# A change to a kernel

A Trainium2 kernel in raw Bass. Each change is traced through the code before it is run; then its result is given, and at the end why.

## The inputs

The reference program's inputs, by name, type and shape:

~~~text
r_dense_features: float32 [512, 128]
ids: int32 [512, 26]
tbl_0: float32 [125000, 128]
tbl_1: float32 [1250, 128]
tbl_2: float32 [1250, 128]
tbl_3: float32 [12500, 128]
tbl_4: float32 [1250, 128]
tbl_5: float32 [12500, 128]
tbl_6: float32 [12500, 128]
tbl_7: float32 [1000, 128]
tbl_8: float32 [1250, 128]
tbl_9: float32 [1250, 128]
tbl_10: float32 [12500, 128]
tbl_11: float32 [1250, 128]
tbl_12: float32 [12500, 128]
tbl_13: float32 [12500, 128]
tbl_14: float32 [1000, 128]
tbl_15: float32 [12500, 128]
tbl_16: float32 [1250, 128]
tbl_17: float32 [1000, 128]
tbl_18: float32 [1250, 128]
tbl_19: float32 [1000, 128]
tbl_20: float32 [1000, 128]
tbl_21: float32 [12500, 128]
tbl_22: float32 [1000, 128]
tbl_23: float32 [1000, 128]
tbl_24: float32 [1000, 128]
tbl_25: float32 [1000, 128]
W_top1: float32 [607, 512]
b_top1: float32 [512]
W_top2: float32 [512, 256]
b_top2: float32 [256]
W_top3: float32 [256, 1]
~~~

## The kernel

This version passes the check below.

~~~python
import concourse.bass as bass
from concourse import mybir
from contextlib import ExitStack
BATCH = 512
D = 128
P = 128
ROWS = [125000, 1250, 1250, 12500, 1250, 12500, 12500, 1000, 1250, 1250, 12500, 1250, 12500,
        12500, 1000, 12500, 1250, 1000, 1250, 1000, 1000, 12500, 1000, 1000, 1000, 1000]
NUM_SPARSE = len(ROWS)
F = NUM_SPARSE + 1
H1, H2 = 512, 256
NT = BATCH // P
ONE_HOT = [7, 14, 17, 19, 20, 22, 23]
GATHERED = [i for i in range(NUM_SPARSE) if i not in ONE_HOT]
ORDER = [0] + [i + 1 for i in ONE_HOT + GATHERED]
G0 = 1 + len(ONE_HOT)
KR = 125
CHUNKS = [ROWS[i] // KR for i in ONE_HOT]
MAXC = max(CHUNKS)
KINDS = sorted(set(CHUNKS))
GROUPS = [GATHERED[i:i + 4] for i in range(0, len(GATHERED), 4)]
NG = len(GATHERED)
DURING_L1, DURING_L2, AFTER_L3 = (0, 1), (2, 3), range(4, len(GROUPS))
Q = 32
SLOTS = 7
SLOT_ROWS = [sum(1 + SLOTS * j + c < F for j in range(4)) * Q for c in range(SLOTS)]
HALF = 16
TABLE_RING = 3
SPLIT_RING = 3
OH_RING = 8
def pair_rows():
    row = D
    for a in range(F):
        for b in range(a + 1, F):
            f, g = sorted((ORDER.index(a), ORDER.index(b)))
            yield Q * ((g - 1) // SLOTS) + f, (g - 1) % SLOTS, row
            row += 1
def dlrm_tower(nc, dense_t, idx_dram, oh_ids, tables, w_pairs, w_dense, b1_dram, w2_dram, b2_dram, w3_dram, out):
    fp32 = mybir.dt.float32
    f32r = mybir.dt.float32r
    i32 = mybir.dt.int32
    ALU = mybir.AluOpType
    ACT = mybir.ActivationFunctionType
    ctx = ExitStack()
    with ctx:
        def sb(name, shape, dt=fp32):
            return ctx.enter_context(nc.sbuf_tensor(name, shape, dt))
        def sem(name):
            return ctx.enter_context(nc.semaphore(name))
        idx = sb("idx", [P, NT, NUM_SPARSE], i32)
        rows = sb("rows", [P, NT, NG, D])
        table = sb("table", [P, TABLE_RING, MAXC * D])
        table_hi = sb("table_hi", [P, SPLIT_RING, MAXC * D], f32r)
        table_lo = sb("table_lo", [P, SPLIT_RING, MAXC * D], f32r)
        ids_all = sb("ids_all", [P, TABLE_RING, BATCH], i32)
        ids_f = sb("ids_f", [P, 2, BATCH])
        square = sb("square", [P, BATCH])
        one = sb("one", [P, 1])
        one_hot = sb("one_hot", [P, OH_RING, BATCH], f32r)
        row_no_i = sb("row_no_i", [P, len(KINDS), MAXC], i32)
        minus_row_no = sb("minus_row_no", [P, len(KINDS)])
        row_no = sb("row_no", [P, len(KINDS), MAXC])
        ident = sb("ident", [P, P])
        e_t = sb("e_t", [D, BATCH, Q])
        dense = sb("dense", [D, BATCH])
        z = sb("z", [P, SLOTS, P])
        wp = sb("wp", [P, SLOTS, H1])
        wd = sb("wd", [P, H1])
        w2 = sb("w2", [P, H1 // P, H2])
        w3 = sb("w3", [P, H2 // P])
        b1 = sb("b1", [P, H1 // P])
        b2 = sb("b2", [P, H2 // P])
        h1 = sb("h1", [P, H1 // P, P])
        h2 = sb("h2", [P, H2 // P, P])
        y = table[0:1, 0, 0:BATCH]
        ps = ctx.enter_context(nc.psum_tensor("ps", [P, 8 * 512], fp32))
        bank = ps[:, :].rearrange("p (k n) -> p k n", k=8)
        gram = ps[:, :].rearrange("p (t n) -> p t n", n=P)
        idx_in = sem("idx_in")
        dense_in = sem("dense_in")
        ids_in = [sem(f"ids_in{i}") for i in range(TABLE_RING)]
        table_in = [[sem(f"table_in{i}_{h}") for h in range(2)] for i in range(TABLE_RING)]
        w_in = sem("w_in")
        wd_in = sem("wd_in")
        rows_in = [[sem(f"rows_in{t}_{q}") for q in range(len(GROUPS))] for t in range(NT)]
        cleared = sem("cleared")
        ident_ready = sem("ident_ready")
        iota_ready = sem("iota_ready")
        row_no_ready = sem("row_no_ready")
        pad_ready = sem("pad_ready")
        dense_ready = sem("dense_ready")
        wd_ready = sem("wd_ready")
        hi_ready = sem("hi_ready")
        lo_ready = sem("lo_ready")
        ids_f_ready = sem("ids_f_ready")
        squared = sem("squared")
        one_hot_dve = sem("one_hot_dve")
        one_hot_act = sem("one_hot_act")
        one_hot_used = sem("one_hot_used")
        transposed = sem("transposed")
        table_kept = sem("table_kept")
        kept_act = sem("kept_act")
        kept_dve = sem("kept_dve")
        gram_done = sem("gram_done")
        z_act = sem("z_act")
        z_dve = sem("z_dve")
        h1_done = sem("h1_done")
        h1_act = sem("h1_act")
        h1_dve = sem("h1_dve")
        h2_done = sem("h2_done")
        h2_act = sem("h2_act")
        h2_dve = sem("h2_dve")
        y_done = sem("y_done")
        y_kept = sem("y_kept")
        stored = sem("stored")
        def half_cols(k, h):
            middle = CHUNKS[k] // 2 * D
            return slice(0, middle) if h == 0 else slice(middle, CHUNKS[k] * D)
        def wait_groups(eng, n):
            eng.wait_ge(kept_act, (n + 1) // 2)
            if n >= 2:
                eng.wait_ge(kept_dve, n // 2)
        def group_places(t, q):
            f = G0 + 4 * q
            return e_t[:, t * P:(t + 1) * P, f:f + len(GROUPS[q])].rearrange("p b f -> p f b")
        def group_bank(t, q):
            n = (t * len(GROUPS) + q) % 2
            return bank[:, 4 + n, 0:P * len(GROUPS[q])].rearrange("p (f b) -> p f b", b=P)
        def take_interactions(copy, t, h, quarters):
            for s in quarters:
                b0 = 4 * HALF * h + s
                for j in range(4):
                    n = min(SLOTS, F - 1 - SLOTS * j)
                    g0 = F * s + 1 + SLOTS * j
                    last = copy(z[Q * j:Q * (j + 1), 0:n, b0:b0 + 4 * HALF - 3:4].rearrange("p c t -> p t c"),
                                gram[Q * s:Q * (s + 1), HALF * h:HALF * (h + 1), g0:g0 + n])
            return last
        block = ctx.enter_context(nc.Block())
        @block.sync
        def _(sp):
            sp.dma_start(idx[:], idx_dram).then_inc(idx_in, 16)
            for k, f in enumerate(ONE_HOT):
                slot = k % TABLE_RING
                src = tables[f].rearrange("(p c) d -> p (c d)", p=KR)
                if k >= TABLE_RING:
                    sp.wait_ge(ids_f_ready, k - TABLE_RING + 1)
                sp.dma_start(ids_all[:, slot, :], oh_ids[k:k + 1, :].partition_broadcast(P)).then_inc(ids_in[slot], 16)
                if k >= TABLE_RING:
                    sp.wait_ge(hi_ready, 2 * (k - TABLE_RING + 1))
                    sp.wait_ge(lo_ready, 2 * (k - TABLE_RING + 1))
                for h in range(2):
                    cols = half_cols(k, h)
                    sp.dma_start(table[0:112, slot, cols], src[0:112, cols]).then_inc(table_in[slot][h], 16)
                    sp.dma_start(table[112:KR, slot, cols], src[112:KR, cols]).then_inc(table_in[slot][h], 16)
                if k == 0:
                    sp.dma_start(dense[:], dense_t).then_inc(dense_in, 16)
            sp.dma_start(wd[:], w_dense[:, 0, :]).then_inc(wd_in, 16)
            sp.dma_start(h1[:].rearrange("p n b -> p (n b)"), w_dense[:, 1, :]).then_inc(wd_in, 16)
            sp.dma_start(wp[:], w_pairs).then_inc(w_in, 16)
            sp.dma_start(w2[:], w2_dram).then_inc(w_in, 16)
            sp.dma_start(w3[:], w3_dram).then_inc(w_in, 16)
            sp.dma_start(b1[:], b1_dram).then_inc(w_in, 16)
            sp.dma_start(b2[:], b2_dram).then_inc(w_in, 16)
            sp.wait_ge(y_kept, NT)
            sp.dma_start(out, y).then_inc(stored, 16)
            sp.wait_ge(stored, 16)
        @block.gpsimd
        def _(pool):
            for i, c in enumerate(KINDS):
                nc.gpsimd.iota(row_no_i[:, i, 0:c], pattern=[[1, c]], base=0, channel_multiplier=c
                               ).then_inc(iota_ready, 1)
            nc.gpsimd.memset(ident[:], 0.0).then_inc(cleared, 1)
            pool.wait_ge(cleared, 1)
            nc.gpsimd.affine_select(out=ident[:], in_=ident[:], compare_op=ALU.not_equal, fill=1.0, base=0,
                                    pattern=[[-1, P]], channel_multiplier=1).then_inc(ident_ready, 1)
            pool.wait_ge(idx_in, 16)
            for t in range(NT):
                for n, f in enumerate(GATHERED):
                    nc.gpsimd.indirect_dma_start(
                        out=rows[:, t, n, :], out_offset=None, in_=tables[f],
                        in_offset=bass.IndirectOffsetOnAxis(ap=idx[:, t, f:f + 1], axis=0),
                    ).then_inc(rows_in[t][n // 4], 16)
        @block.vector
        def _(dve):
            nc.vector.memset(e_t[:, :, F:Q], 0.0).then_inc(pad_ready, 1)
            dve.wait_ge(iota_ready, len(KINDS))
            for i, c in enumerate(KINDS):
                nc.vector.tensor_copy(row_no[:, i, 0:c], row_no_i[:, i, 0:c]).then_inc(row_no_ready, 1)
                nc.vector.tensor_scalar(minus_row_no[:, i:i + 1], row_no_i[:, i, c - 1:c], -1.0, None, ALU.mult
                                        ).then_inc(row_no_ready, 1)
            nc.vector.memset(one[:], 1.0).then_inc(row_no_ready, 1)
            dve.wait_ge(row_no_ready, 2 * len(KINDS) + 1)
            for k in range(len(ONE_HOT)):
                kind = KINDS.index(CHUNKS[k])
                for c in range(CHUNKS[k] - 1):
                    if c in (0, CHUNKS[k] // 2):
                        h = int(c > 0)
                        cols = half_cols(k, h)
                        dve.wait_ge(hi_ready, 2 * k + h + 1)
                        if k >= SPLIT_RING:
                            dve.wait_ge(one_hot_used, sum(CHUNKS[:k - SPLIT_RING + 1]))
                        nc.vector.tensor_tensor(table_lo[0:KR, k % SPLIT_RING, cols],
                                                table[0:KR, k % TABLE_RING, cols],
                                                table_hi[0:KR, k % SPLIT_RING, cols].bitcast(fp32), ALU.subtract
                                                ).then_inc(lo_ready, 1)
                        if c == 0:
                            dve.wait_ge(ids_f_ready, k + 1)
                    n = sum(CHUNKS[:k]) + c
                    if n >= OH_RING:
                        dve.wait_ge(one_hot_used, n - OH_RING + 1)
                    nc.vector.tensor_scalar(one_hot[0:KR, n % OH_RING, :], ids_f[0:KR, k % 2, :],
                                            row_no[0:KR, kind, c:c + 1], None, ALU.is_equal
                                            ).then_inc(one_hot_dve, 1)
            dve.wait_ge(wd_in, 32)
            nc.vector.tensor_tensor(wd[:], wd[:], h1[:].rearrange("p n b -> p (n b)"), ALU.add).then_inc(wd_ready, 1)
            def keep_groups(t, qs):
                for q in qs:
                    n = t * len(GROUPS) + q
                    if n % 2:
                        dve.wait_ge(transposed, n + 1)
                        nc.vector.tensor_copy(group_places(t, q), group_bank(t, q)).then_inc(kept_dve, 1)
            keep_groups(0, range(len(GROUPS)))
            for t in range(NT):
                for h in range(2):
                    dve.wait_ge(gram_done, 2 * t + h + 1)
                    take_interactions(nc.vector.tensor_copy, t, h, (0, 1)).then_inc(z_dve, 1)
                if t == 0:
                    dve.wait_ge(w_in, 16 * 5)
                for n in (1, 3):
                    dve.wait_ge(h1_done, 4 * t + n + 1)
                    nc.vector.tensor_scalar(h1[:, n, :], bank[:, n, 0:P], b1[:, n:n + 1], 0.0, ALU.add, ALU.max
                                            ).then_inc(h1_dve, 1)
                if t < NT - 1:
                    keep_groups(t + 1, DURING_L1)
                dve.wait_ge(h2_done, 2 * t + 2)
                nc.vector.tensor_scalar(h2[:, 1, :], bank[:, 7, 0:P], b2[:, 1:2], 0.0, ALU.add, ALU.max
                                        ).then_inc(h2_dve, 1)
                if t < NT - 1:
                    keep_groups(t + 1, DURING_L2)
                    keep_groups(t + 1, AFTER_L3)
        @block.scalar
        def _(act):
            def keep_table(k):
                act.wait_ge(one_hot_used, sum(CHUNKS[:k + 1]))
                nc.scalar.copy(e_t[:, :, 1 + k], bank[:, 4 + k % 2, :]).then_inc(table_kept, 1)
            def split(k):
                slot = k % TABLE_RING
                act.wait_ge(ids_in[slot], 16 * (k // TABLE_RING + 1))
                if k >= 2:
                    act.wait_ge(one_hot_dve, sum(c - 1 for c in CHUNKS[:k - 1]))
                    act.wait_ge(one_hot_act, k - 1)
                nc.scalar.copy(ids_f[:, k % 2, :], ids_all[:, slot, :]).then_inc(ids_f_ready, 1)
                for h in range(2):
                    cols = half_cols(k, h)
                    act.wait_ge(table_in[slot][h], 32 * (k // TABLE_RING + 1))
                    if k >= SPLIT_RING:
                        act.wait_ge(one_hot_used, sum(CHUNKS[:k - SPLIT_RING + 1]))
                    nc.scalar.copy(table_hi[0:KR, k % SPLIT_RING, cols], table[0:KR, slot, cols]).then_inc(hi_ready, 1)
            split(0)
            for k in range(len(ONE_HOT)):
                if k + 1 < len(ONE_HOT):
                    split(k + 1)
                if k == 0:
                    act.wait_ge(dense_in, 16)
                    nc.scalar.copy(e_t[:, :, 0], dense[:]).then_inc(dense_ready, 1)
                    act.wait_ge(row_no_ready, 2 * len(KINDS) + 1)
                kind = KINDS.index(CHUNKS[k])
                n = sum(CHUNKS[:k + 1]) - 1
                act.wait_ge(ids_f_ready, k + 1)
                if k:
                    act.wait_ge(one_hot_act, k)
                nc.scalar.activation(square[0:KR, :], ids_f[0:KR, k % 2, :], ACT.Square,
                                     bias=minus_row_no[0:KR, kind:kind + 1]).then_inc(squared, 1)
                act.wait_ge(squared, k + 1)
                if n >= OH_RING:
                    act.wait_ge(one_hot_used, n - OH_RING + 1)
                nc.scalar.activation(one_hot[0:KR, n % OH_RING, :], square[0:KR, :], ACT.Relu,
                                     bias=one[0:KR, :], scale=-2.0).then_inc(one_hot_act, 1)
                if k >= 1:
                    keep_table(k - 1)
            keep_table(len(ONE_HOT) - 1)
            def keep_groups(t, qs):
                for q in qs:
                    n = t * len(GROUPS) + q
                    if n % 2 == 0:
                        act.wait_ge(transposed, n + 1)
                        nc.scalar.copy(group_places(t, q), group_bank(t, q)).then_inc(kept_act, 1)
            keep_groups(0, range(len(GROUPS)))
            for t in range(NT):
                for h in range(2):
                    act.wait_ge(gram_done, 2 * t + h + 1)
                    take_interactions(nc.scalar.copy, t, h, (2, 3)).then_inc(z_act, 1)
                if t == 0:
                    act.wait_ge(w_in, 16 * 5)
                for n in (0, 2):
                    act.wait_ge(h1_done, 4 * t + n + 1)
                    nc.scalar.activation(h1[:, n, :], bank[:, n, 0:P], ACT.Relu, bias=b1[:, n:n + 1]
                                         ).then_inc(h1_act, 1)
                if t < NT - 1:
                    keep_groups(t + 1, DURING_L1)
                act.wait_ge(h2_done, 2 * t + 1)
                nc.scalar.activation(h2[:, 0, :], bank[:, 6, 0:P], ACT.Relu, bias=b2[:, 0:1]).then_inc(h2_act, 1)
                if t < NT - 1:
                    keep_groups(t + 1, DURING_L2)
                act.wait_ge(y_done, t + 1)
                nc.scalar.copy(y[:, t * P:(t + 1) * P], bank[0:1, 6, P:2 * P]).then_inc(y_kept, 1)
                if t < NT - 1:
                    keep_groups(t + 1, AFTER_L3)
        @block.tensor
        def _(pe):
            n = 0
            for k in range(len(ONE_HOT)):
                if k >= 2:
                    pe.wait_ge(table_kept, k - 1)
                for c in range(CHUNKS[k]):
                    if c in (0, CHUNKS[k] // 2):
                        pe.wait_ge(hi_ready, 2 * k + int(c > 0) + 1)
                        pe.wait_ge(lo_ready, 2 * k + int(c > 0) + 1)
                    if c < CHUNKS[k] - 1:
                        pe.wait_ge(one_hot_dve, n - k + 1)
                    else:
                        pe.wait_ge(one_hot_act, k + 1)
                    rows_c = slice(c * D, (c + 1) * D)
                    nc.tensor.matmul(bank[:, 4 + k % 2, :], table_hi[0:KR, k % SPLIT_RING, rows_c],
                                     one_hot[0:KR, n % OH_RING, :], start=c == 0, stop=False)
                    nc.tensor.matmul(bank[:, 4 + k % 2, :], table_lo[0:KR, k % SPLIT_RING, rows_c],
                                     one_hot[0:KR, n % OH_RING, :], start=False, stop=c == CHUNKS[k] - 1
                                     ).then_inc(one_hot_used, 1)
                    n += 1
            pe.wait_ge(ident_ready, 1)
            pe.wait_ge(table_kept, len(ONE_HOT))
            def transpose_groups(t, qs):
                for q in qs:
                    n = t * len(GROUPS) + q
                    pe.wait_ge(rows_in[t][q], 16 * len(GROUPS[q]))
                    if n >= 2:
                        wait_groups(pe, n - 1)
                    for i in range(len(GROUPS[q])):
                        last = nc.tensor.transpose(group_bank(t, q)[:, i, :], rows[:, t, 4 * q + i, :], ident[:])
                    last.then_inc(transposed, 1)
            transpose_groups(0, range(len(GROUPS)))
            for t in range(NT):
                wait_groups(pe, (t + 1) * len(GROUPS))
                if t == 0:
                    pe.wait_ge(pad_ready, 1)
                    pe.wait_ge(dense_ready, 1)
                for g in range(P // 4):
                    if g == HALF and t:
                        pe.wait_ge(y_kept, t)
                    four = slice(t * P + 4 * g, t * P + 4 * g + 4)
                    last = nc.tensor.matmul(gram[:, g, 0:4 * F], e_t[:, four, :].rearrange("p s f -> p (s f)"),
                                            e_t[:, four, 0:F], start=True, stop=True)
                    if g % HALF == HALF - 1:
                        last.then_inc(gram_done, 1)
                cols = slice(t * P, (t + 1) * P)
                if t == 0:
                    pe.wait_ge(wd_ready, 1)
                    pe.wait_ge(w_in, 16 * 5)
                pe.wait_ge(z_act, 2 * t + 1)
                pe.wait_ge(z_dve, 2 * t + 1)
                for n in range(H1 // P):
                    nc.tensor.matmul(bank[:, n, 0:P], wd[:, n * P:(n + 1) * P], dense[:, cols], start=True, stop=False)
                pe.wait_ge(z_act, 2 * t + 2)
                pe.wait_ge(z_dve, 2 * t + 2)
                for n in range(H1 // P):
                    out_cols = slice(n * P, (n + 1) * P)
                    for c in range(SLOTS):
                        k = SLOT_ROWS[c]
                        last = nc.tensor.matmul(bank[:, n, 0:P], wp[0:k, c, out_cols], z[0:k, c, :],
                                                start=False, stop=c == SLOTS - 1)
                    last.then_inc(h1_done, 1)
                if t < NT - 1:
                    transpose_groups(t + 1, DURING_L1)
                for m in range(H2 // P):
                    for n in range(H1 // P):
                        if m == 0:
                            if n % 2 == 0:
                                pe.wait_ge(h1_act, 2 * t + n // 2 + 1)
                            else:
                                pe.wait_ge(h1_dve, 2 * t + n // 2 + 1)
                        last = nc.tensor.matmul(bank[:, 6 + m, 0:P], w2[:, n, m * P:(m + 1) * P], h1[:, n, :],
                                                start=n == 0, stop=n == H1 // P - 1)
                    last.then_inc(h2_done, 1)
                if t < NT - 1:
                    transpose_groups(t + 1, DURING_L2)
                pe.wait_ge(h2_act, t + 1)
                nc.tensor.matmul(bank[0:1, 6, P:2 * P], w3[:, 0:1], h2[:, 0, :], start=True, stop=False)
                pe.wait_ge(h2_dve, t + 1)
                nc.tensor.matmul(bank[0:1, 6, P:2 * P], w3[:, 1:2], h2[:, 1, :], start=False, stop=True
                                 ).then_inc(y_done, 1)
                if t < NT - 1:
                    transpose_groups(t + 1, AFTER_L3)
def kernel(**inputs):
    import numpy as np
    import concourse.bacc as bacc
    from concourse.bass_utils import run_bass_kernel_spmd
    ids = np.asarray(inputs["ids"])
    w1 = np.asarray(inputs["W_top1"])
    pairs = D + F * (F - 1) // 2
    w_pairs = np.zeros((P, SLOTS, H1), w1.dtype)
    for p, c, row in pair_rows():
        w_pairs[p, c] = w1[row]
    laid_out = {
        "dense_t": np.asarray(inputs["r_dense_features"]).T,
        "idx": ids.reshape(NT, P, NUM_SPARSE).transpose(1, 0, 2),
        "oh_ids": ids.T[ONE_HOT],
        "w_pairs": w_pairs,
        "w_dense": np.stack([w1[0:D], w1[pairs:pairs + D]], axis=1),
        "b1": np.asarray(inputs["b_top1"]).reshape(H1 // P, P).T,
        "w2": np.asarray(inputs["W_top2"]).reshape(H1 // P, P, H2).transpose(1, 0, 2),
        "b2": np.asarray(inputs["b_top2"]).reshape(H2 // P, P).T,
        "w3": np.asarray(inputs["W_top3"]).reshape(H2 // P, P).T,
    }
    laid_out.update({f"tbl_{i}": inputs[f"tbl_{i}"] for i in range(NUM_SPARSE)})
    nc = bacc.Bacc("TRN2", target_bir_lowering=False, num_devices=1)
    arrays, dram = {}, {}
    for name, a in laid_out.items():
        a = np.ascontiguousarray(a)
        arrays[f"in_{name}"] = a
        dram[name] = nc.dram_tensor(f"in_{name}", a.shape, mybir.dt.from_np(a.dtype), kind="ExternalInput").ap()
    out = nc.dram_tensor("out_y", (1, BATCH), mybir.dt.float32, kind="ExternalOutput").ap()
    dlrm_tower(nc, dram["dense_t"], dram["idx"], dram["oh_ids"], [dram[f"tbl_{i}"] for i in range(NUM_SPARSE)],
               dram["w_pairs"], dram["w_dense"], dram["b1"], dram["w2"], dram["b2"], dram["w3"], out)
    result = run_bass_kernel_spmd(nc, [arrays], core_ids=[0])
    return result.results[0]["out_y"].reshape(BATCH, 1)
~~~

## The check

Each version is built for the chip and then run in the instruction-level simulator with its race detector on. The run must end, and the outputs must be finite and agree with the reference within bounds. A version can fail by a data race, a semaphore race, a deadlock, NaN or inf, wrong values, a read of memory that it has not written, or a refusal by the build. The simulator fills memory that was never written with NaN and refuses most reads of bytes that still belong to an earlier tile.

## Change 1, to the kernel above

~~~diff
--- before.py
+++ after.py
@@ -20,14 +20,17 @@
 KINDS = sorted(set(CHUNKS))
 GROUPS = [GATHERED[i:i + 4] for i in range(0, len(GATHERED), 4)]
 NG = len(GATHERED)
-DURING_L1, DURING_L2, AFTER_L3 = (0, 1), (2, 3), range(4, len(GROUPS))
+AFTER_QUARTER = [[0], [1], [2], range(3, len(GROUPS))]
+SPLIT_AFTER = [[0, 1], [2], [3], [4], [5], [6], [7], []]
 Q = 32
 SLOTS = 7
-SLOT_ROWS = [sum(1 + SLOTS * j + c < F for j in range(4)) * Q for c in range(SLOTS)]
-HALF = 16
+NQ = 4
+QS = P // NQ
+PAIR = 2 * P
+PARTS = SLOTS + 1
 TABLE_RING = 3
 SPLIT_RING = 3
-OH_RING = 8
+OH_RING = 4
 def pair_rows():
     row = D
     for a in range(F):
@@ -35,7 +38,7 @@
             f, g = sorted((ORDER.index(a), ORDER.index(b)))
             yield Q * ((g - 1) // SLOTS) + f, (g - 1) % SLOTS, row
             row += 1
-def dlrm_tower(nc, dense_t, idx_dram, oh_ids, tables, w_pairs, w_dense, b1_dram, w2_dram, b2_dram, w3_dram, out):
+def dlrm_tower(nc, dense_t, idx_dram, oh_ids, tables, w1_dram, wb_dram, b1_dram, w2_dram, b2_dram, w3_dram, out):
     fp32 = mybir.dt.float32
     f32r = mybir.dt.float32r
     i32 = mybir.dt.int32
@@ -48,8 +51,10 @@
         def sem(name):
             return ctx.enter_context(nc.semaphore(name))
         idx = sb("idx", [P, NT, NUM_SPARSE], i32)
-        rows = sb("rows", [P, NT, NG, D])
-        table = sb("table", [P, TABLE_RING, MAXC * D])
+        rows = sb("rows", [P, 2, NG, D])
+        space = sb("space", [P, PARTS * H1])
+        table = space[:, 0:TABLE_RING * MAXC * D].rearrange("p (r n) -> p r n", r=TABLE_RING)
+        w1 = space[:, :].rearrange("p (c n) -> p c n", c=PARTS)
         table_hi = sb("table_hi", [P, SPLIT_RING, MAXC * D], f32r)
         table_lo = sb("table_lo", [P, SPLIT_RING, MAXC * D], f32r)
         ids_all = sb("ids_all", [P, TABLE_RING, BATCH], i32)
@@ -63,33 +68,43 @@
         ident = sb("ident", [P, P])
         e_t = sb("e_t", [D, BATCH, Q])
         dense = sb("dense", [D, BATCH])
+        dense_hi = sb("dense_hi", [D, BATCH], f32r)
+        dense_lo = sb("dense_lo", [D, BATCH], f32r)
         z = sb("z", [P, SLOTS, P])
-        wp = sb("wp", [P, SLOTS, H1])
-        wd = sb("wd", [P, H1])
+        z_hi = sb("z_hi", [P, SLOTS, PAIR], f32r)
+        z_lo = sb("z_lo", [P, SLOTS, PAIR], f32r)
+        w1_hi = sb("w1_hi", [P, PARTS, H1], f32r)
+        w1_lo = sb("w1_lo", [P, PARTS, H1], f32r)
         w2 = sb("w2", [P, H1 // P, H2])
         w3 = sb("w3", [P, H2 // P])
         b1 = sb("b1", [P, H1 // P])
         b2 = sb("b2", [P, H2 // P])
-        h1 = sb("h1", [P, H1 // P, P])
-        h2 = sb("h2", [P, H2 // P, P])
-        y = table[0:1, 0, 0:BATCH]
+        h1 = sb("h1", [P, H1 // P, PAIR])
+        h2 = square[:, :].rearrange("p (m b) -> p m b", m=H2 // P)
+        y = ids_f[0:1, 0, :]
         ps = ctx.enter_context(nc.psum_tensor("ps", [P, 8 * 512], fp32))
         bank = ps[:, :].rearrange("p (k n) -> p k n", k=8)
-        gram = ps[:, :].rearrange("p (t n) -> p t n", n=P)
+        gram = ps[:, :].rearrange("p (k t n) -> p k t n", k=4, n=P)
+        l1_bank = [4, 5, 0, 1]
         idx_in = sem("idx_in")
         dense_in = sem("dense_in")
         ids_in = [sem(f"ids_in{i}") for i in range(TABLE_RING)]
         table_in = [[sem(f"table_in{i}_{h}") for h in range(2)] for i in range(TABLE_RING)]
         w_in = sem("w_in")
-        wd_in = sem("wd_in")
+        w1_in = sem("w1_in")
         rows_in = [[sem(f"rows_in{t}_{q}") for q in range(len(GROUPS))] for t in range(NT)]
         cleared = sem("cleared")
         ident_ready = sem("ident_ready")
         iota_ready = sem("iota_ready")
         row_no_ready = sem("row_no_ready")
         pad_ready = sem("pad_ready")
+        z_cleared = sem("z_cleared")
         dense_ready = sem("dense_ready")
-        wd_ready = sem("wd_ready")
+        dense_hi_ready = sem("dense_hi_ready")
+        dense_lo_ready = sem("dense_lo_ready")
+        w1_summed = sem("w1_summed")
+        w1_hi_ready = sem("w1_hi_ready")
+        w1_lo_ready = sem("w1_lo_ready")
         hi_ready = sem("hi_ready")
         lo_ready = sem("lo_ready")
         ids_f_ready = sem("ids_f_ready")
@@ -104,6 +119,8 @@
         gram_done = sem("gram_done")
         z_act = sem("z_act")
         z_dve = sem("z_dve")
+        z_hi_ready = sem("z_hi_ready")
+        z_lo_ready = sem("z_lo_ready")
         h1_done = sem("h1_done")
         h1_act = sem("h1_act")
         h1_dve = sem("h1_dve")
@@ -125,16 +142,20 @@
             return e_t[:, t * P:(t + 1) * P, f:f + len(GROUPS[q])].rearrange("p b f -> p f b")
         def group_bank(t, q):
             n = (t * len(GROUPS) + q) % 2
-            return bank[:, 4 + n, 0:P * len(GROUPS[q])].rearrange("p (f b) -> p f b", b=P)
-        def take_interactions(copy, t, h, quarters):
-            for s in quarters:
-                b0 = 4 * HALF * h + s
+            return bank[:, 6 + n, 0:P * len(GROUPS[q])].rearrange("p (f b) -> p f b", b=P)
+        def take_interactions(copy, t, q, quadrants):
+            two_banks = gram[:, (t % 2 * NQ + q) % 3, :, :]
+            for s in quadrants:
+                b0 = QS * q + s
                 for j in range(4):
                     n = min(SLOTS, F - 1 - SLOTS * j)
                     g0 = F * s + 1 + SLOTS * j
-                    last = copy(z[Q * j:Q * (j + 1), 0:n, b0:b0 + 4 * HALF - 3:4].rearrange("p c t -> p t c"),
-                                gram[Q * s:Q * (s + 1), HALF * h:HALF * (h + 1), g0:g0 + n])
+                    last = copy(z[Q * j:Q * (j + 1), 0:n, b0:b0 + QS - 3:4].rearrange("p c t -> p t c"),
+                                two_banks[Q * s:Q * (s + 1), :, g0:g0 + n])
             return last
+        def z_cols(t, q):
+            b0 = QS * q
+            return slice(b0, b0 + QS), slice(t % 2 * P + b0, t % 2 * P + b0 + QS)
         block = ctx.enter_context(nc.Block())
         @block.sync
         def _(sp):
@@ -154,14 +175,15 @@
                     sp.dma_start(table[112:KR, slot, cols], src[112:KR, cols]).then_inc(table_in[slot][h], 16)
                 if k == 0:
                     sp.dma_start(dense[:], dense_t).then_inc(dense_in, 16)
-            sp.dma_start(wd[:], w_dense[:, 0, :]).then_inc(wd_in, 16)
-            sp.dma_start(h1[:].rearrange("p n b -> p (n b)"), w_dense[:, 1, :]).then_inc(wd_in, 16)
-            sp.dma_start(wp[:], w_pairs).then_inc(w_in, 16)
             sp.dma_start(w2[:], w2_dram).then_inc(w_in, 16)
             sp.dma_start(w3[:], w3_dram).then_inc(w_in, 16)
             sp.dma_start(b1[:], b1_dram).then_inc(w_in, 16)
             sp.dma_start(b2[:], b2_dram).then_inc(w_in, 16)
-            sp.wait_ge(y_kept, NT)
+            sp.wait_ge(hi_ready, 2 * len(ONE_HOT))
+            sp.wait_ge(lo_ready, 2 * len(ONE_HOT))
+            sp.dma_start(space[:], w1_dram).then_inc(w1_in, 16)
+            sp.dma_start(h1[:, 0:2, :].rearrange("p n b -> p (n b)"), wb_dram).then_inc(w1_in, 16)
+            sp.wait_ge(y_kept, NT // 2)
             sp.dma_start(out, y).then_inc(stored, 16)
             sp.wait_ge(stored, 16)
         @block.gpsimd
@@ -176,13 +198,16 @@
             pool.wait_ge(idx_in, 16)
             for t in range(NT):
                 for n, f in enumerate(GATHERED):
+                    if t >= 2 and n % 4 == 0:
+                        pool.wait_ge(transposed, (t - 2) * len(GROUPS) + n // 4 + 1)
                     nc.gpsimd.indirect_dma_start(
-                        out=rows[:, t, n, :], out_offset=None, in_=tables[f],
+                        out=rows[:, t % 2, n, :], out_offset=None, in_=tables[f],
                         in_offset=bass.IndirectOffsetOnAxis(ap=idx[:, t, f:f + 1], axis=0),
                     ).then_inc(rows_in[t][n // 4], 16)
         @block.vector
         def _(dve):
             nc.vector.memset(e_t[:, :, F:Q], 0.0).then_inc(pad_ready, 1)
+            nc.vector.memset(z[3 * Q:P, F - 1 - 3 * SLOTS:SLOTS, :], 0.0).then_inc(z_cleared, 1)
             dve.wait_ge(iota_ready, len(KINDS))
             for i, c in enumerate(KINDS):
                 nc.vector.tensor_copy(row_no[:, i, 0:c], row_no_i[:, i, 0:c]).then_inc(row_no_ready, 1)
@@ -211,8 +236,9 @@
                     nc.vector.tensor_scalar(one_hot[0:KR, n % OH_RING, :], ids_f[0:KR, k % 2, :],
                                             row_no[0:KR, kind, c:c + 1], None, ALU.is_equal
                                             ).then_inc(one_hot_dve, 1)
-            dve.wait_ge(wd_in, 32)
-            nc.vector.tensor_tensor(wd[:], wd[:], h1[:].rearrange("p n b -> p (n b)"), ALU.add).then_inc(wd_ready, 1)
+            dve.wait_ge(dense_hi_ready, 1)
+            nc.vector.tensor_tensor(dense_lo[:], dense[:], dense_hi[:].bitcast(fp32), ALU.subtract
+                                    ).then_inc(dense_lo_ready, 1)
             def keep_groups(t, qs):
                 for q in qs:
                     n = t * len(GROUPS) + q
@@ -220,29 +246,44 @@
                         dve.wait_ge(transposed, n + 1)
                         nc.vector.tensor_copy(group_places(t, q), group_bank(t, q)).then_inc(kept_dve, 1)
             keep_groups(0, range(len(GROUPS)))
+            dve.wait_ge(w1_in, 32)
+            nc.vector.tensor_tensor(w1[:, SLOTS, :], w1[:, SLOTS, :], h1[:, 0:2, :].rearrange("p n b -> p (n b)"),
+                                    ALU.add).then_inc(w1_summed, 1)
             for t in range(NT):
-                for h in range(2):
-                    dve.wait_ge(gram_done, 2 * t + h + 1)
-                    take_interactions(nc.vector.tensor_copy, t, h, (0, 1)).then_inc(z_dve, 1)
-                if t == 0:
-                    dve.wait_ge(w_in, 16 * 5)
+                for q in range(NQ):
+                    i = NQ * t + q
+                    dve.wait_ge(gram_done, i + 1)
+                    if i >= NQ:
+                        dve.wait_ge(z_hi_ready, i - NQ + 1)
+                        dve.wait_ge(z_lo_ready, i - NQ + 1)
+                    take_interactions(nc.vector.tensor_copy, t, q, (0, 1)).then_inc(z_dve, 1)
+                    cols, pair_cols = z_cols(t, q)
+                    dve.wait_ge(z_hi_ready, i + 1)
+                    nc.vector.tensor_tensor(z_lo[:, :, pair_cols], z[:, :, cols], z_hi[:, :, pair_cols].bitcast(fp32),
+                                            ALU.subtract).then_inc(z_lo_ready, 1)
+                    if t < NT - 1:
+                        keep_groups(t + 1, AFTER_QUARTER[q])
+                    for c in SPLIT_AFTER[i] if t < 2 else ():
+                        dve.wait_ge(w1_hi_ready, c + 1)
+                        nc.vector.tensor_tensor(w1_lo[:, c, :], w1[:, c, :], w1_hi[:, c, :].bitcast(fp32),
+                                                ALU.subtract).then_inc(w1_lo_ready, 1)
+                if t % 2 == 0:
+                    continue
+                u = t // 2
+                if u == 0:
+                    dve.wait_ge(w_in, 16 * 4)
                 for n in (1, 3):
-                    dve.wait_ge(h1_done, 4 * t + n + 1)
-                    nc.vector.tensor_scalar(h1[:, n, :], bank[:, n, 0:P], b1[:, n:n + 1], 0.0, ALU.add, ALU.max
-                                            ).then_inc(h1_dve, 1)
-                if t < NT - 1:
-                    keep_groups(t + 1, DURING_L1)
-                dve.wait_ge(h2_done, 2 * t + 2)
-                nc.vector.tensor_scalar(h2[:, 1, :], bank[:, 7, 0:P], b2[:, 1:2], 0.0, ALU.add, ALU.max
+                    dve.wait_ge(h1_done, 4 * u + n + 1)
+                    nc.vector.tensor_scalar(h1[:, n, :], bank[:, l1_bank[n], 0:PAIR], b1[:, n:n + 1], 0.0,
+                                            ALU.add, ALU.max).then_inc(h1_dve, 1)
+                dve.wait_ge(h2_done, 2 * u + 2)
+                nc.vector.tensor_scalar(h2[:, 1, :], bank[:, 3, 0:PAIR], b2[:, 1:2], 0.0, ALU.add, ALU.max
                                         ).then_inc(h2_dve, 1)
-                if t < NT - 1:
-                    keep_groups(t + 1, DURING_L2)
-                    keep_groups(t + 1, AFTER_L3)
         @block.scalar
         def _(act):
             def keep_table(k):
                 act.wait_ge(one_hot_used, sum(CHUNKS[:k + 1]))
-                nc.scalar.copy(e_t[:, :, 1 + k], bank[:, 4 + k % 2, :]).then_inc(table_kept, 1)
+                nc.scalar.copy(e_t[:, :, 1 + k], bank[:, 6 + k % 2, :]).then_inc(table_kept, 1)
             def split(k):
                 slot = k % TABLE_RING
                 act.wait_ge(ids_in[slot], 16 * (k // TABLE_RING + 1))
@@ -263,6 +304,7 @@
                 if k == 0:
                     act.wait_ge(dense_in, 16)
                     nc.scalar.copy(e_t[:, :, 0], dense[:]).then_inc(dense_ready, 1)
+                    nc.scalar.copy(dense_hi[:], dense[:]).then_inc(dense_hi_ready, 1)
                     act.wait_ge(row_no_ready, 2 * len(KINDS) + 1)
                 kind = KINDS.index(CHUNKS[k])
                 n = sum(CHUNKS[:k + 1]) - 1
@@ -286,26 +328,39 @@
                         act.wait_ge(transposed, n + 1)
                         nc.scalar.copy(group_places(t, q), group_bank(t, q)).then_inc(kept_act, 1)
             keep_groups(0, range(len(GROUPS)))
+            act.wait_ge(w1_in, 32)
+            act.wait_ge(w1_summed, 1)
             for t in range(NT):
-                for h in range(2):
-                    act.wait_ge(gram_done, 2 * t + h + 1)
-                    take_interactions(nc.scalar.copy, t, h, (2, 3)).then_inc(z_act, 1)
-                if t == 0:
-                    act.wait_ge(w_in, 16 * 5)
+                for q in range(NQ):
+                    i = NQ * t + q
+                    act.wait_ge(gram_done, i + 1)
+                    if i >= NQ:
+                        act.wait_ge(z_hi_ready, i - NQ + 1)
+                        act.wait_ge(z_lo_ready, i - NQ + 1)
+                    take_interactions(nc.scalar.copy, t, q, (2, 3)).then_inc(z_act, 1)
+                    cols, pair_cols = z_cols(t, q)
+                    act.wait_ge(z_act, i + 1)
+                    act.wait_ge(z_dve, i + 1)
+                    if i == 0:
+                        act.wait_ge(z_cleared, 1)
+                    nc.scalar.copy(z_hi[:, :, pair_cols], z[:, :, cols]).then_inc(z_hi_ready, 1)
+                    if t < NT - 1:
+                        keep_groups(t + 1, AFTER_QUARTER[q])
+                    for c in SPLIT_AFTER[i] if t < 2 else ():
+                        nc.scalar.copy(w1_hi[:, c, :], w1[:, c, :]).then_inc(w1_hi_ready, 1)
+                if t % 2 == 0:
+                    continue
+                u = t // 2
+                if u == 0:
+                    act.wait_ge(w_in, 16 * 4)
                 for n in (0, 2):
-                    act.wait_ge(h1_done, 4 * t + n + 1)
-                    nc.scalar.activation(h1[:, n, :], bank[:, n, 0:P], ACT.Relu, bias=b1[:, n:n + 1]
+                    act.wait_ge(h1_done, 4 * u + n + 1)
+                    nc.scalar.activation(h1[:, n, :], bank[:, l1_bank[n], 0:PAIR], ACT.Relu, bias=b1[:, n:n + 1]
                                          ).then_inc(h1_act, 1)
-                if t < NT - 1:
-                    keep_groups(t + 1, DURING_L1)
-                act.wait_ge(h2_done, 2 * t + 1)
-                nc.scalar.activation(h2[:, 0, :], bank[:, 6, 0:P], ACT.Relu, bias=b2[:, 0:1]).then_inc(h2_act, 1)
-                if t < NT - 1:
-                    keep_groups(t + 1, DURING_L2)
-                act.wait_ge(y_done, t + 1)
-                nc.scalar.copy(y[:, t * P:(t + 1) * P], bank[0:1, 6, P:2 * P]).then_inc(y_kept, 1)
-                if t < NT - 1:
-                    keep_groups(t + 1, AFTER_L3)
+                act.wait_ge(h2_done, 2 * u + 1)
+                nc.scalar.activation(h2[:, 0, :], bank[:, 2, 0:PAIR], ACT.Relu, bias=b2[:, 0:1]).then_inc(h2_act, 1)
+                act.wait_ge(y_done, u + 1)
+                nc.scalar.copy(y[:, u * PAIR:(u + 1) * PAIR], bank[0:1, 2, PAIR:2 * PAIR]).then_inc(y_kept, 1)
         @block.tensor
         def _(pe):
             n = 0
@@ -321,9 +376,9 @@
                     else:
                         pe.wait_ge(one_hot_act, k + 1)
                     rows_c = slice(c * D, (c + 1) * D)
-                    nc.tensor.matmul(bank[:, 4 + k % 2, :], table_hi[0:KR, k % SPLIT_RING, rows_c],
+                    nc.tensor.matmul(bank[:, 6 + k % 2, :], table_hi[0:KR, k % SPLIT_RING, rows_c],
                                      one_hot[0:KR, n % OH_RING, :], start=c == 0, stop=False)
-                    nc.tensor.matmul(bank[:, 4 + k % 2, :], table_lo[0:KR, k % SPLIT_RING, rows_c],
+                    nc.tensor.matmul(bank[:, 6 + k % 2, :], table_lo[0:KR, k % SPLIT_RING, rows_c],
                                      one_hot[0:KR, n % OH_RING, :], start=False, stop=c == CHUNKS[k] - 1
                                      ).then_inc(one_hot_used, 1)
                     n += 1
@@ -336,60 +391,67 @@
                     if n >= 2:
                         wait_groups(pe, n - 1)
                     for i in range(len(GROUPS[q])):
-                        last = nc.tensor.transpose(group_bank(t, q)[:, i, :], rows[:, t, 4 * q + i, :], ident[:])
+                        last = nc.tensor.transpose(group_bank(t, q)[:, i, :], rows[:, t % 2, 4 * q + i, :], ident[:])
                     last.then_inc(transposed, 1)
             transpose_groups(0, range(len(GROUPS)))
             for t in range(NT):
+                u = t // 2
                 wait_groups(pe, (t + 1) * len(GROUPS))
                 if t == 0:
                     pe.wait_ge(pad_ready, 1)
                     pe.wait_ge(dense_ready, 1)
-                for g in range(P // 4):
-                    if g == HALF and t:
-                        pe.wait_ge(y_kept, t)
-                    four = slice(t * P + 4 * g, t * P + 4 * g + 4)
-                    last = nc.tensor.matmul(gram[:, g, 0:4 * F], e_t[:, four, :].rearrange("p s f -> p (s f)"),
-                                            e_t[:, four, 0:F], start=True, stop=True)
-                    if g % HALF == HALF - 1:
-                        last.then_inc(gram_done, 1)
-                cols = slice(t * P, (t + 1) * P)
-                if t == 0:
-                    pe.wait_ge(wd_ready, 1)
-                    pe.wait_ge(w_in, 16 * 5)
-                pe.wait_ge(z_act, 2 * t + 1)
-                pe.wait_ge(z_dve, 2 * t + 1)
+                for q in range(NQ):
+                    i = t % 2 * NQ + q
+                    if i >= 3:
+                        pe.wait_ge(z_act, NQ * t + q - 2)
+                        pe.wait_ge(z_dve, NQ * t + q - 2)
+                    elif i == 1 and u:
+                        pe.wait_ge(y_kept, u)
+                    for g in range(QS // 4):
+                        b0 = t * P + q * QS + 4 * g
+                        last = nc.tensor.matmul(gram[:, i % 3, g, 0:4 * F],
+                                                e_t[:, b0:b0 + 4, :].rearrange("p s f -> p (s f)"),
+                                                e_t[:, b0:b0 + 4, 0:F], start=True, stop=True)
+                    last.then_inc(gram_done, 1)
+                    if t < NT - 1:
+                        transpose_groups(t + 1, AFTER_QUARTER[q])
+                if t % 2 == 0:
+                    continue
+                cols = slice(u * PAIR, (u + 1) * PAIR)
+                def layer1(n, part, in_hi, in_lo, start, stop):
+                    out = bank[:, l1_bank[n], 0:PAIR]
+                    w_cols = slice(n * P, (n + 1) * P)
+                    nc.tensor.matmul(out, w1_hi[:, part, w_cols], in_hi, start=start, stop=False)
+                    nc.tensor.matmul(out, w1_hi[:, part, w_cols], in_lo, start=False, stop=False)
+                    return nc.tensor.matmul(out, w1_lo[:, part, w_cols], in_hi, start=False, stop=stop)
+                if u == 0:
+                    pe.wait_ge(dense_lo_ready, 1)
+                    pe.wait_ge(w1_hi_ready, PARTS)
+                    pe.wait_ge(w1_lo_ready, PARTS)
+                pe.wait_ge(z_act, NQ * t + 3)
+                pe.wait_ge(z_dve, NQ * t + 3)
                 for n in range(H1 // P):
-                    nc.tensor.matmul(bank[:, n, 0:P], wd[:, n * P:(n + 1) * P], dense[:, cols], start=True, stop=False)
-                pe.wait_ge(z_act, 2 * t + 2)
-                pe.wait_ge(z_dve, 2 * t + 2)
+                    layer1(n, SLOTS, dense_hi[:, cols], dense_lo[:, cols], True, False)
+                pe.wait_ge(z_lo_ready, NQ * (t + 1))
                 for n in range(H1 // P):
-                    out_cols = slice(n * P, (n + 1) * P)
                     for c in range(SLOTS):
-                        k = SLOT_ROWS[c]
-                        last = nc.tensor.matmul(bank[:, n, 0:P], wp[0:k, c, out_cols], z[0:k, c, :],
-                                                start=False, stop=c == SLOTS - 1)
+                        last = layer1(n, c, z_hi[:, c, :], z_lo[:, c, :], False, c == SLOTS - 1)
                     last.then_inc(h1_done, 1)
-                if t < NT - 1:
-                    transpose_groups(t + 1, DURING_L1)
                 for m in range(H2 // P):
                     for n in range(H1 // P):
                         if m == 0:
                             if n % 2 == 0:
-                                pe.wait_ge(h1_act, 2 * t + n // 2 + 1)
+                                pe.wait_ge(h1_act, 2 * u + n // 2 + 1)
                             else:
-                                pe.wait_ge(h1_dve, 2 * t + n // 2 + 1)
-                        last = nc.tensor.matmul(bank[:, 6 + m, 0:P], w2[:, n, m * P:(m + 1) * P], h1[:, n, :],
+                                pe.wait_ge(h1_dve, 2 * u + n // 2 + 1)
+                        last = nc.tensor.matmul(bank[:, 2 + m, 0:PAIR], w2[:, n, m * P:(m + 1) * P], h1[:, n, :],
                                                 start=n == 0, stop=n == H1 // P - 1)
                     last.then_inc(h2_done, 1)
-                if t < NT - 1:
-                    transpose_groups(t + 1, DURING_L2)
-                pe.wait_ge(h2_act, t + 1)
-                nc.tensor.matmul(bank[0:1, 6, P:2 * P], w3[:, 0:1], h2[:, 0, :], start=True, stop=False)
-                pe.wait_ge(h2_dve, t + 1)
-                nc.tensor.matmul(bank[0:1, 6, P:2 * P], w3[:, 1:2], h2[:, 1, :], start=False, stop=True
-                                 ).then_inc(y_done, 1)
-                if t < NT - 1:
-                    transpose_groups(t + 1, AFTER_L3)
+                y_row = bank[0:1, 2, PAIR:2 * PAIR]
+                pe.wait_ge(h2_act, u + 1)
+                nc.tensor.matmul(y_row, w3[:, 0:1], h2[:, 0, :], start=True, stop=False)
+                pe.wait_ge(h2_dve, u + 1)
+                nc.tensor.matmul(y_row, w3[:, 1:2], h2[:, 1, :], start=False, stop=True).then_inc(y_done, 1)
 def kernel(**inputs):
     import numpy as np
     import concourse.bacc as bacc
@@ -397,15 +459,16 @@
     ids = np.asarray(inputs["ids"])
     w1 = np.asarray(inputs["W_top1"])
     pairs = D + F * (F - 1) // 2
-    w_pairs = np.zeros((P, SLOTS, H1), w1.dtype)
+    w1_laid = np.zeros((P, PARTS, H1), w1.dtype)
     for p, c, row in pair_rows():
-        w_pairs[p, c] = w1[row]
+        w1_laid[p, c] = w1[row]
+    w1_laid[:, SLOTS] = w1[0:D]
     laid_out = {
         "dense_t": np.asarray(inputs["r_dense_features"]).T,
         "idx": ids.reshape(NT, P, NUM_SPARSE).transpose(1, 0, 2),
         "oh_ids": ids.T[ONE_HOT],
-        "w_pairs": w_pairs,
-        "w_dense": np.stack([w1[0:D], w1[pairs:pairs + D]], axis=1),
+        "w1": w1_laid.reshape(P, PARTS * H1),
+        "wb": w1[pairs:pairs + D],
         "b1": np.asarray(inputs["b_top1"]).reshape(H1 // P, P).T,
         "w2": np.asarray(inputs["W_top2"]).reshape(H1 // P, P, H2).transpose(1, 0, 2),
         "b2": np.asarray(inputs["b_top2"]).reshape(H2 // P, P).T,
@@ -420,6 +483,6 @@
         dram[name] = nc.dram_tensor(f"in_{name}", a.shape, mybir.dt.from_np(a.dtype), kind="ExternalInput").ap()
     out = nc.dram_tensor("out_y", (1, BATCH), mybir.dt.float32, kind="ExternalOutput").ap()
     dlrm_tower(nc, dram["dense_t"], dram["idx"], dram["oh_ids"], [dram[f"tbl_{i}"] for i in range(NUM_SPARSE)],
-               dram["w_pairs"], dram["w_dense"], dram["b1"], dram["w2"], dram["b2"], dram["w3"], out)
+               dram["w1"], dram["wb"], dram["b1"], dram["w2"], dram["b2"], dram["w3"], out)
     result = run_bass_kernel_spmd(nc, [arrays], core_ids=[0])
     return result.results[0]["out_y"].reshape(BATCH, 1)
~~~

### Trace

1. Hunks in order.
- Constants: AFTER_QUARTER, SPLIT_AFTER, NQ=4, QS=32, PAIR=256 and PARTS=8; OH_RING goes 8→4.
- Buffers: `rows` becomes a ring of two. `space` holds `table`, then `w1`. dense, z and w1 get hi/lo f32r copies. `h2` lies over `square`, `y` over `ids_f`.
- PSUM: tables and transposes move to banks 6/7. Grams use bank pairs 0/1, 2/3, 4/5. Layer 1 uses banks 4,5,0,1, layer 2 and y use 2,3.
- Semaphores: w1_in, w1_summed, w1_hi/lo_ready, z_hi/lo_ready, z_cleared and dense_hi/lo_ready come; wd ones go; w_in now totals 64.
- sync, gpsimd, vector, scalar, tensor: quarters replace halves, and layers 1–3 run once per two tiles.
- Host: weights are laid out as [128, 8·512], plus `wb`.

2. Constants by hand. Every ONE_HOT table has 1000 rows, so CHUNKS = 8 each, MAXC 8, KINDS [8]. GATHERED has 19 entries, giving five groups (4,4,4,4,3). F=27. `table` needs 3·1024 = 3072 of the 4096 words of `space`.

3. Does SBUF hold it? Bytes per partition: idx 416, rows 19456, space 16384, table_hi/lo 24576, ids_all 6144, ids_f 4096, square 2048, one 4, one_hot 8192, row numbers 68, ident 512, e_t 65536, three dense 6144, z 3584, z_hi/lo 14336, w1_hi/lo 32768, w2 4096, w3/b1/b2 32, h1 4096. Sum: 212488. The Trainium skill's SBUF page gives 224 KiB less 16 KiB, 212992, as usable. It leaves 504 bytes. Rounding the small tensors to 32 bytes adds about 120. It fits narrowly; the builder's own small constants are not printed.

4. Does OH_RING=4 lock the one-hot pipeline? DVE chunk n waits for `one_hot_used` n-3; ACT's n=8k+7 waits for 8k+4. For k=0, DVE makes chunks 0..3 freely, PE uses them once hi/lo of half 0 are there, and ACT's chunk 7 then waits for 4. DVE c=3 of table k needs 8k used, including ACT's chunk of table k-1, which ACT issued in iteration k-1. ACT's split(k+1) before it asks for `one_hot_dve` 7k, tables already finished by DVE without table k. PE at table k needs `table_kept` k-1, given in ACT iteration k-1. `lo` of half 1 comes before DVE's c=4 one-hot wait, so PE's c=4 is fed. k=6 follows the same pattern. No cycle.

5. Is `space` overwritten early? SP waits `hi_ready` 14 and `lo_ready` 14, all readers of `table`, before `sp.dma_start(space[:], w1_dram)`. Both weight DMAs add to w1_in, and every wait is for the full 32. DVE sums slot 7 into `w1` and `h1` is then dead; ACT waits `w1_summed`. DVE's later read of its own sum stands behind w1_hi_ready 8, which follows w1_summed.

6. The `rows` ring: for t=2, n=0 Pool waits transposed 1; n=16 waits 5; for t=3, n=0 waits 6. Each is exactly the transpose of the same group of tile t-2. PE reaches those without needing t+2 rows, so the queue moves.

7. Gram banks. t=0 quarters 0,1,2 take pairs 0,1,2; quarter 3 takes pair 0 after z counts ≥1. t=1,q=0 (i=4) pair 1 after ≥2; q=3 (i=7) pair 1 after 5, the reader of i=4. The consumers use `(t % 2 * NQ + q) % 3`, the same index.
At t=2, i=0 has no wait in its branch. Who last held banks 0/1? Layer 1 n=2,3, read by ACT and DVE; PE waited `h1_act` 2 and `h1_dve` 2 in layer 2. i=1 has banks 2/3: `y_kept` 1 covers bank 2, `h2_dve` 1 covers bank 3. i=2 has banks 4/5, n=0,1, covered by the same h1 waits. ACT and DVE read different quadrants (s=2,3 against 0,1).

8. Layer 1 starts after z counts 7: pairs 0 and 2 (i=6, i=5) are read out, while i=7 may still be read in banks 2/3. It writes only 4,5,0,1. Layer 2 writes 2,3 after z_lo_ready 8, past that read. The four open accumulations lie in separate banks, so no start clears another's bits. y's start in bank 2 comes after `h2_act`, when columns 0:256 are read.

9. z. Quarter q covers columns 32q+s by 4, eight of them; the end is 99+29=128. Blocks j=0..2 fill seven slots, j=3 fills five. Are partitions 96..127 slots 5,6 written? `memset(z[3 * Q:P, F - 1 - 3 * SLOTS:SLOTS, :]` fills 5:7, and ACT waits z_cleared before its first copy into z_hi. The rows for f=27..31 are finite from the pad of e_t, with zero weights. ACT waits z_act and z_dve i+1 before z_hi; DVE's z_lo waits z_hi_ready. Rewriting at i≥4 waits both z_hi and z_lo of i-4. z_hi/z_lo columns return at t=2 behind gram_done 9, which PE issues after u=0's layer 1, and matmuls complete in program order.

10. Deadlock over the quarters: PE's q=3 at t=0 transposes n=8, 9, needing groups up to 6 and 7 kept; group 7 is kept by DVE after quarter 2. DVE's w1_lo waits w1_hi_ready c+1, which ACT gives after its keeps, themselves needing only transposes already issued for that quarter. SPLIT_AFTER gives c=0..7 over i=0..6 on both engines, so w1 totals 8 are met before layer 1.

11. Removed waits: PE no longer waits w_in before w2, w3. It waits h1_act, and ACT's first h1 follows `act.wait_ge(w_in, 16 * 4)`, four DMAs in all. PE's dense_hi read follows dense_lo_ready, itself behind dense_hi_ready.

12. Aliases: `square` has its last Relu read before one_hot_act 7, far ahead of h2_done. `ids_f` slot 0 is last read for k=6; y is written after y_done. SP's store waits y_kept 2, matching one per pair. DMA `wb` fits h1[:,0:2,:], 512 words.

13. Operands and values: both operands of layer 1 are f32r written as f32r, N=256, output within a bank. hi·hi, hi·lo and lo·hi leave only lo·lo out, which is tiny. Two-input DVE ops all start at partition 0. The weight rows follow the same pair_rows, and the dense slot is w1[0:D] plus wb.

14. Weighing: no fault was followed to an end. The riskiest new access is the unwaited gram at t=2, closed by `pe.wait_ge(h1_act, 2 * u + n // 2 + 1)` and `pe.wait_ge(h1_dve, 2 * u + n // 2 + 1)`; the narrow SBUF total is the remaining doubt. The forecast is that it passes.

Verdict before the run: it passes the check (chance of passing: 85 in 100).

### Result

The version passed the check.

## Why change 1 passed

A near version was refused by the build:

~~~text
AssertionError: ran out of SBUF while allocating tensor h2 (dt.float32[128, 2, 256]); need 2048B, have 224B (base=229120, top=229344)
  line 485, in kernel: dlrm_tower(nc, dram["dense_t"], dram["idx"], dram["oh_ids"], [dram[f"tbl_{i}"] for i in range(NUM_SPARSE)],
  line 83, in dlrm_tower: h2 = sb("h2", [P, H2 // P, PAIR])
  line 50, in sb: return ctx.enter_context(nc.sbuf_tensor(name, shape, dt))
~~~

From that version to this one:

~~~diff
--- before.py
+++ after.py
@@ -81,6 +81,6 @@
         b2 = sb("b2", [P, H2 // P])
         h1 = sb("h1", [P, H1 // P, PAIR])
-        h2 = sb("h2", [P, H2 // P, PAIR])
-        y = square[0:1, :]
+        h2 = square[:, :].rearrange("p (m b) -> p m b", m=H2 // P)
+        y = ids_f[0:1, 0, :]
         ps = ctx.enter_context(nc.psum_tensor("ps", [P, 8 * 512], fp32))
         bank = ps[:, :].rearrange("p (k n) -> p k n", k=8)
~~~

The risk is space in SBUF. The printed tensors add up to 212488 bytes per partition, or 212608 with `one`, `minus_row_no`, `w3`, `b1` and `b2` rounded to 32 bytes. The near version gave `h2` its own 2048 bytes and was refused: "need 2048B, have 224B (base=229120, top=229344)". `h2` was its last allocation and the rest is the same, so this version ends at 229120 with 224 bytes free. The 16512 bytes beyond 212608 are likely the 16 KiB scratch of the Trainium skill's SBUF page plus 128 of the builder's.

The line `h2 = square[:, :].rearrange("p (m b) -> p m b", m=H2 // P)` removes that allocation: `square` holds 512 words, exactly 2 × 256. Its last reader is the Relu that raises `one_hot_act` to 7. PE waits for that before table 6's last matmuls, and both `h2` writers wait on the far later `h2_done`.

The alias forces `y` to move, because in the near version `y` lay in `square`: the first pair's results would sit where the second pair's `h2` is written (that mixture was not run). `y = ids_f[0:1, 0, :]` uses bytes last read for k=6, and `y_done` comes after. The deciding rules are the builder's limit, from the message, and the order of reads and writes, from the code.

On a chip. No chip run of this version is shown, and a pass in the simulator leaves that open.

The trace in hindsight. The forecast was right. Step 3 decided it, with its byte sum, and step 12 closed the two aliases that make the sum fit. Recounted, 212488 and the 120 bytes of rounding stand. Step 3 left the builder's own use open: the message puts the free space at 224 bytes, so that doubt is settled. Steps 4, 6, 7 and 10 were recounted too: 8k+4, transposed 1, 5 and 6, z counts 1, 2 and 5, and group 7 kept after quarter 2 all agree. Step 3 touched an unprinted fact, the builder's own use, and said so; step 13's "which is tiny" rests on the precision of f32r, which is not printed either, and did not say so.

To carry over. When a change fills SBUF almost to the limit and saves bytes by laying one tensor over another, add up every tensor in bytes, then find the old tensor's last read and the wait that puts it before the new first write. Move any earlier alias of the same bytes whose data must outlive that write.
